# A change to a kernel

A Trainium2 kernel in raw Bass. Each change is traced through the code before it is run; then its result is given, and at the end why.

## The inputs

From the reference program:

~~~python
kernel_name = 'mk_dlrm_tower_d1_rec_r8_28bdd8'
~~~

The reference program's inputs, by name, type and shape:

~~~text
r_dense_t: float32 [512, 256]
ids: int32 [512, 26]
tbl_0: float32 [1250, 64]
tbl_1: float32 [12500, 64]
tbl_2: float32 [12500, 64]
tbl_3: float32 [1250, 64]
tbl_4: float32 [12500, 64]
tbl_5: float32 [1250, 64]
tbl_6: float32 [1250, 64]
tbl_7: float32 [1000, 64]
tbl_8: float32 [1250, 64]
tbl_9: float32 [1250, 64]
tbl_10: float32 [1000, 64]
tbl_11: float32 [1250, 64]
tbl_12: float32 [1250, 64]
tbl_13: float32 [1000, 64]
tbl_14: float32 [1000, 64]
tbl_15: float32 [125000, 64]
tbl_16: float32 [125000, 64]
tbl_17: float32 [1000, 64]
tbl_18: float32 [12500, 64]
tbl_19: float32 [1250, 64]
tbl_20: float32 [1250, 64]
tbl_21: float32 [1000, 64]
tbl_22: float32 [125000, 64]
tbl_23: float32 [12500, 64]
tbl_24: float32 [12500, 64]
tbl_25: float32 [1000, 64]
W_top1: float32 [768, 512]
b_top1: float32 [512]
W_top2: float32 [512, 256]
b_top2: float32 [256]
W_top3: float32 [256, 1]
L0_rec_Wd: float32 [128, 256]
L0_rec_gd: float32 [128]
L0_rec_bd: float32 [128]
L0_rec_Ws: float32 [128, 64]
L0_rec_gs: float32 [128]
L0_rec_bs: float32 [128]
L0_rec_Wsi: float32 [32, 26]
L0_rec_gsi: float32 [32]
L0_rec_bsi: float32 [32]
L0_rec_Wl: float32 [512, 528]
L0_rec_gl: float32 [512]
L0_rec_bl: float32 [512]
~~~

## The kernel

This version passes the check below. Parts that the changes do not touch are left out, as marked.

~~~python
from contextlib import ExitStack
import numpy as np
import concourse.bass as bass
from concourse import mybir
ALU = mybir.AluOpType
ACT = mybir.ActivationFunctionType
AX_X = mybir.AxisListType.X
F32 = mybir.dt.float32
BF16 = mybir.dt.bfloat16
I32 = mybir.dt.int32
P = 128
EPS = 1e-5
B = 512
NF = 26
D = 64
E = 128
PR = 32
DENSE = 256
OUT = 512
KEPT = 384
H1 = 512
H2 = 256
GROUP = 128
NG = B // GROUP
TILES = GROUP * NF // P
PAIRS = TILES // 2
HALF = TILES // 2
QS = 16
QUARTERS = GROUP // QS
BLOCKS = QUARTERS // 2
QUAD = 4 * D
ITEMS = 2 * PR + 3
SLOTS = QS // 4
NB = GROUP // 4
KC = PR // 8
ROW_ONE, ROW_S, ROW_XS = 32, 64, 96
ROWS_X = ROW_XS + 1
def span(k):
    return P * k // NF, (P * k + P - 1) // NF
SPANS = [span(k)[1] - span(k)[0] + 1 for k in range(HALF)]
AT = [sum(SPANS[:k]) for k in range(HALF)]
NSPAN = sum(SPANS)
def pieces(k):
    lo, hi = span(k)
    out = []
    for c in range(BLOCKS):
        a, b = max(lo, QS * c), min(hi, QS * c + QS - 1)
        if a <= b:
            out.append((c, (a - QS * c) * PR, (b - a + 1) * PR, (AT[k] + a - lo) * PR))
    return out
LAST_PAIR = [(QS * NF * (c + 1) - 1) // P for c in range(BLOCKS)]
FIRST_PAIR = [QS * NF * c // P for c in range(BLOCKS)]
STEPS = NG * PAIRS
QUADS = STEPS // 2
QUADS_AHEAD = 3
TICKS = 4
def pairs_at(tick, lag, n=STEPS):
    k, rest = divmod(tick - lag, TICKS)
    return [k] if rest == 0 and 0 <= k < n else []
def quads_at(tick, lag):
    return [k // 2 for k in pairs_at(tick, lag) if k % 2 == 0]
def blocks_at(tick, lag):
    return [BLOCKS * (k // PAIRS) + c for k in pairs_at(tick, lag) for c in range(BLOCKS) if LAST_PAIR[c] == k % PAIRS]
def groups_at(tick, lag, n=NG):
    return [g for g in range(n) if TICKS * PAIRS * (g + 1) + lag == tick]
def gram_entry(p, k):
    i, c = p % PR, KC * (p // PR) + k
    return None if i == c else (i, c) if i > c else (PR - 1 - i, PR - 1 - c)
STACKING = 16 * 4 * 4
ACT_PARTS = [(1, 1), (1, 2), (1, 3), (3, 2), (3, 3)]
POOL_PARTS = [(2, 0), (2, 1), (2, 2), (2, 3)]
DVE_PARTS = [(a, r) for a in range(4) for r in range(4) if (a, r) not in ACT_PARTS + POOL_PARTS]
EARLY = NB // 2
NTU, NPC = 2, 2
def wait_if_any(eng, semaphore, value):
    if value > 0:
        eng.wait_ge(semaphore, value)
def dlrm_tower(nc, t):
    ctx = ExitStack()
    with ctx:
        def sb(name, shape, dt=F32):
            return ctx.enter_context(nc.sbuf_tensor(name, shape, dt))
        def pb(name, shape):
            return ctx.enter_context(nc.psum_tensor(name, shape, F32))
        def sem(name):
            return ctx.enter_context(nc.semaphore(name))
        index_parts = sb("index_parts", [P, NG * TILES + HALF], I32)
        ids, bases = index_parts[:, 0:NG * TILES], index_parts[:, NG * TILES:]
        rows_at = sb("rows_at", [P, NG * TILES // HALF, HALF], I32)
        emb = sb("emb", [P, NG * TILES, D])
        embT = sb("embT", [P, 2, QUAD])
        prod = sb("prod", [P, 2, QUAD])
        u_sum = sb("u_sum", [P, 2, 4])
        u_ms = sb("u_ms", [P, 2, 4])
        u_sd = sb("u_sd", [P, 2, 4])
        u_r = sb("u_r", [P, 2, 4])
        cs = sb("cs", [P, 2, QS, PR])
        ysq = sb("ysq", [P, 2, QS, PR])
        y_ms = sb("y_ms", [P, 2, 2, QS])
        y_sd = sb("y_sd", [P, 2, 2, QS])
        y_r = sb("y_r", [P, 2, 2, QS])
        T = sb("T", [P, GROUP // 2, ITEMS])
        gram = sb("gram", [P, 2, ITEMS, NB])
        z = [sb(f"z{i}", [P, 2, 4, KC, NB]) for i in range(2)]
        zm = [sb(f"zm{i}", [P, KC, 4, NB]) for i in range(2)]
        zx = [sb(f"zx{i}", [P, 4, NB]) for i in range(2)]
        f_bn = sb("f_bn", [P, 6])
        f_mv = sb("f_mv", [P, 2])
        f_sd = sb("f_sd", [P, 1])
        f_r = sb("f_r", [P, 1])
        znorm = sb("znorm", [P, KEPT])
        zT = sb("zT", [P, KEPT // P, GROUP])
        dense1 = sb("dense1", [P, H1 // P, (NG - 1) * GROUP])
        h1 = sb("h1", [P, H1 // P, GROUP])
        h2 = sb("h2", [P, H2 // P, GROUP])
        y_row = sb("y_row", [1, B])
        wbd = sb("wbd", [P, NSPAN, PR])
        proj_w = sb("proj_w", [P, P + E])
        ident = proj_w[:, 0:P]
        wsT = proj_w[:, P:]
        wc = sb("wc", [P, P])
        mbd = sb("mbd", [P, P])
        wg = sb("wg", [P, E])
        comb_w = sb("comb_w", [P, HALF * PR + NSPAN + E + 2])
        wsi_rows = comb_w[:, 0:HALF * PR].rearrange("p (k c) -> p k c", c=PR)
        in_span = comb_w[:, HALF * PR:HALF * PR + NSPAN]
        gs_b = comb_w[:, HALF * PR + NSPAN:HALF * PR + NSPAN + E]
        gdbd = comb_w[:, HALF * PR + NSPAN + E:]
        wsi_m = sb("wsi_m", [P, HALF])
        ws_m = sb("ws_m", [P, 1])
        bias9 = sb("bias9", [P, E + PR])
        sel9 = sb("sel9", [P, 3, E + PR])
        part = sb("part", [P, 3, E + PR], BF16)
        rest = sb("rest", [P, 2, E + PR])
        chosen = sb("chosen", [P, 3, E + PR])
        acc9 = sb("acc9", [P, E + PR])
        bias_l = sb("bias_l", [P, E], BF16)
        bias_r = sb("bias_r", [P, QS, PR], BF16)
        wdT = sb("wdT", [P, DENSE // P, E])
        wd_m = sb("wd_m", [P, DENSE // P])
        denseT = sb("denseT", [P, DENSE // P, B])
        xsq = sb("xsq", [P, NG, E])
        x_ms = sb("x_ms", [P, NG])
        x_sd = sb("x_sd", [P, NG])
        x_r = sb("x_r", [P, NG])
        x_rows = sb("x_rows", [P, NG, E])
        xT = sb("xT", [P, B])
        xs = sb("xs", [P, NG, 4, NB])
        wl = sb("wl", [P, KC, OUT])
        wlx = sb("wlx", [PR, OUT])
        wl5 = sb("wl5", [P, OUT])
        gb = sb("gb", [P, 4, KC])
        gg = sb("gg", [P, 4, KC])
        sel = sb("sel", [P, 2, KC, PR])
        fold = sb("fold", [P, KC, ROWS_X])
        fold_b = sb("fold_b", [P, KC, PR])
        foldx = sb("foldx", [PR, ROWS_X])
        gbsi = sb("gbsi", [PR, 2])
        mask = sb("mask", [P, KC], I32)
        glbl = sb("glbl", [P, 2, KEPT // P])
        w1 = sb("w1", [P, (KEPT + DENSE) // P, H1])
        b1 = sb("b1", [P, H1 // P])
        w2 = sb("w2", [P, H1 // P, H2])
        b2 = sb("b2", [P, H2 // P])
        w3 = sb("w3", [P, H2 // P])
        ones = sb("ones", [P, P])
        eps = sb("eps", [P, 1])
        warm = sb("warm", [P, 1])
        TU = [pb(f"tu{i}", [P, 512]) for i in range(NTU)]
        PC = [pb(f"pc{i}", [P, QS, PR]) for i in range(NPC)]
        PY = [pb(f"py{i}", [P, QS, PR]) for i in range(2)]
        PZ = pb("pz", [P, 512])
        PZv = PZ[:, 0:SLOTS * ITEMS].rearrange("p (b c) -> p c b", c=ITEMS)
        PF = pb("pf", [P, 512])
        l_ids = sem("l_ids")
        l_proj = sem("l_proj")
        l_comb = sem("l_comb")
        l_nine = sem("l_nine")
        l_dense = sem("l_dense")
        l_late = sem("l_late")
        rows_ready = sem("rows_ready")
        gathered = [sem(f"gathered{pair}") for pair in range(STEPS)]
        consts_ready = sem("consts_ready")
        t_done = sem("t_done")
        wc_done = sem("wc_done")
        m_done = sem("m_done")
        v_done = sem("v_done")
        c_done = sem("c_done")
        y_done = sem("y_done")
        z_done = sem("z_done")
        f_done = sem("f_done")
        tz_done = sem("tz_done")
        m1_done = sem("m1_done")
        m2_done = sem("m2_done")
        m3_done = sem("m3_done")
        x_done = sem("x_done")
        sc_done = sem("sc_done")
        sc_ready = sem("sc_ready")
        xs_done = sem("xs_done")
        xt_done = sem("xt_done")
        w5_done = sem("w5_done")
        d1_done = sem("d1_done")
        embT_ready = sem("embT_ready")
        wc_ready = sem("wc_ready")
        mbd_ready = sem("mbd_ready")
        u_sd_ready = sem("u_sd_ready")
        cs_ready = sem("cs_ready")
        ysq_ready = sem("ysq_ready")
        y_sd_ready = sem("y_sd_ready")
        xcol_ready = sem("xcol_ready")
        gram_ready = sem("gram_ready")
        f_sd_ready = sem("f_sd_ready")
        zT_ready = sem("zT_ready")
        h1_ready = sem("h1_ready")
        h2_ready = sem("h2_ready")
        y_ready = sem("y_ready")
        x_ms_ready = sem("x_ms_ready")
        xT_ready = sem("xT_ready")
        x_sd_ready = sem("x_sd_ready")
        xs_ready = sem("xs_ready")
        zx_xs_ready = sem("zx_xs_ready")
        wl5_ready = sem("wl5_ready")
        d1_ready = sem("d1_ready")
        dve_setup = sem("dve_setup")
        wsT_ready = sem("wsT_ready")
        wbd_ready = sem("wbd_ready")
        wsi_ready = sem("wsi_ready")
        wd_ready = sem("wd_ready")
        bias_ready = sem("bias_ready")
        x_r_ready = sem("x_r_ready")
        x_rows_ready = sem("x_rows_ready")
        wl_ready = sem("wl_ready")
        fold_ready = sem("fold_ready")
        wg_ready = sem("wg_ready")
        multiplied = sem("multiplied")
        u_sum_ready = sem("u_sum_ready")
        u_ms_ready = sem("u_ms_ready")
        u_r_ready = sem("u_r_ready")
        scaled = sem("scaled")
        y_ms_ready = sem("y_ms_ready")
        y_r_ready = sem("y_r_ready")
        T_ready = sem("T_ready")
        f_bn_ready = sem("f_bn_ready")
        f_mv_ready = sem("f_mv_ready")
        f_r_ready = sem("f_r_ready")
        znorm_ready = sem("znorm_ready")
        h1_sum_ready = sem("h1_sum_ready")
        stacked = [sem(f"stacked{i}") for i in range(2)]
        late_stacked = sem("late_stacked")
        linear_ready = sem("linear_ready")
        turned = sem("turned")
        merged = sem("merged")
        stored = sem("stored")
        def f_bank(g):
            return PF if g < NG - 1 else PY[0][:, :, :].rearrange("p b c -> p (b c)")
        def folded(g, a, r, columns):
            at = PR * (a % 2) + KC * r
            of = gram[PR * a:PR * a + PR, g % 2, at:at + KC, columns]
            row, k, column = of.ap
            return bass.AP(of.tensor, of.offset, [row, (NB * (PR - KC - 2 * KC * r), 2), k, column])
        def layer1(g, m):
            return PF[:, P * m:P * m + P] if g < NG - 1 else [*TU, *(c[:, :, :].rearrange("p b c -> p (b c)") for c in PC)][m][:, 0:P]
        def layer2(g, m):
            return PF[:, P * m:P * m + P] if g < NG - 1 else [PF, PZ][m][:, 0:P]
        def layer3(g):
            return PF[0:1, 0:GROUP] if g < NG - 1 else TU[0][0:1, 0:GROUP]
        block = ctx.enter_context(nc.Block())
        @block.sync
        def _(sp):
            sp.dma_start(index_parts[:, :], t["index_parts"]).then_inc(l_ids, 16)
            sp.dma_start(proj_w[:, :], t["proj_w"]).then_inc(l_proj, 16)
            sp.wait_ge(l_ids, 16)
            sp.dma_start(bias9[:, 0:E], t["bs"].partition_broadcast(P)).then_inc(l_nine, 16)
            sp.dma_start(sel9[:, :, :], t["sel9"]).then_inc(l_nine, 16)
            sp.wait_ge(gathered[5], 32)
            for dst, src in ((wl, "wl"), (wlx, "wlx"), (gb, "gb"), (sel, "sel"), (gbsi, "gbsi"), (mask, "mask"),
                             (glbl, "glbl"), (w1, "w1"), (b1, "b1"), (w2, "w2"), (b2, "b2"), (w3, "w3")):
                sp.dma_start(dst[tuple(slice(None) for _ in dst.shape)], t[src]).then_inc(l_late, 16)
            def stack(g, samples):
                sp.wait_ge(gram_ready, g * QUARTERS + samples.stop // SLOTS)
                wait_if_any(sp, f_done, g - 1)
                for a in range(4):
                    for r in range(4):
                        sp.dma_start(z[g % 2][PR * r:PR * r + PR, :, a, :, samples], folded(g, a, r, samples)).then_inc(stacked[g % 2], 16)
            for g in range(NG - 1):
                stack(g, slice(0, NB))
            sp.wait_ge(y_ready, NG)
            sp.dma_start(t["out"].rearrange("b one -> one b"), y_row[:, :]).then_inc(stored, 16)
            sp.wait_ge(stored, 16)
        @block.gpsimd
        def _(pool):
            pool.memset(eps[:, :], EPS).then_inc(consts_ready, 1)
            pool.memset(ones[:, :], 1.0).then_inc(consts_ready, 1)
            pool.memset(mbd[:, :], 0.0).then_inc(consts_ready, 1)
            pool.memset(T[:, :, ITEMS - 1:ITEMS], 1.0).then_inc(consts_ready, 1)
            pool.memset(fold[:, :, :], 0.0).then_inc(consts_ready, 1)
            pool.memset(foldx[:, :], 0.0).then_inc(consts_ready, 1)
            for i in range(2):
                pool.memset(zx[i][:, :, :], 0.0).then_inc(consts_ready, 1)
            pool.wait_ge(consts_ready, 8)
            for i in range(2):
                pool.memset(zx[i][ROW_ONE:ROW_ONE + 1, :, :], 1.0).then_inc(consts_ready, 1)
            pool.wait_ge(consts_ready, 10)
            def gather(pairs):
                for pair in pairs:
                    g, j = divmod(pair, PAIRS)
                    if pair % 2 == 0:
                        wait_if_any(pool, t_done, pair // 2 + 1 - QUADS_AHEAD)
                    for half in range(2):
                        pool.indirect_dma_start(
                            emb[:, 2 * pair + half, :], None, t["tables"],
                            bass.IndirectOffsetOnAxis(ap=rows_at[:, 2 * g + half, j:j + 1], axis=0),
                        ).then_inc(gathered[pair], 16)
            pool.wait_ge(rows_ready, 1)
            gather(range(STEPS))
            last = NG - 1
            pool.wait_ge(gram_ready, NG * QUARTERS - QUARTERS // 2)
            pool.wait_ge(f_done, last - 1)
            for a in range(4):
                for r in range(4):
                    pool.tensor_copy(z[last % 2][PR * r:PR * r + PR, :, a, :, 0:EARLY], folded(last, a, r, slice(0, EARLY)))
            pool.wait_ge(gram_ready, NG * QUARTERS)
            for a, r in POOL_PARTS:
                i = pool.tensor_copy(z[last % 2][PR * r:PR * r + PR, :, a, :, EARLY:], folded(last, a, r, slice(EARLY, NB)))
            i.then_inc(late_stacked, 1)
        @block.tensor
        def _(pe):
            def transposes(i):
                for half in range(2):
                    pe.wait_ge(gathered[2 * i + half], 32)
                    if half == 0:
                        wait_if_any(pe, multiplied, i + 1 - NTU)
                    if half == 0 and i == 0:
                        pe.wait_ge(l_proj, 16)
                    if half == 0 and i == 1:
                        pe.wait_ge(mbd_ready, 1)
                    mm = pe.transpose(TU[i % NTU][:, P * half:P * half + P],
                                      emb[:, 4 * i + 2 * half:4 * i + 2 * half + 2, :].rearrange("p t d -> p (t d)"), ident)
                mm.then_inc(t_done, 1)
            def spread_products(i):
                pe.wait_ge(embT_ready, i + 1)
                if i == 0:
                    pe.wait_ge(mbd_ready, 1)
                for half in range(2):
                    mm = pe.matmul(TU[i % NTU][:, QUAD + P * half:QUAD + P * half + P],
                                   embT[:, i % 2, P * half:P * half + P], mbd[:, :], start=True, stop=True)
                mm.then_inc(v_done, 1)
            def combine(step):
                g, j = divmod(step, PAIRS)
                pe.wait_ge(scaled, (g * PAIRS + j) // 2 + 1)
                if g == 0:
                    pe.wait_ge(wbd_ready, j + 1)
                of = emb[:, 2 * (g * PAIRS + j):2 * (g * PAIRS + j) + 2, :].rearrange("p t d -> p (t d)")
                for c, col, n, at in pieces(j):
                    m = BLOCKS * g + c
                    first = j == FIRST_PAIR[c]
                    if first:
                        wait_if_any(pe, cs_ready, m + 1 - NPC)
                    mm = pe.matmul(PC[m % NPC][:, :, :].rearrange("p b c -> p (b c)")[:, col:col + n], of,
                                   wbd[:, :, :].rearrange("p b c -> p (b c)")[:, at:at + n],
                                   start=first, stop=col + n == QS * PR, skip_group_check=True)
                    if j == LAST_PAIR[c]:
                        mm.then_inc(c_done, 1)
            def project(m):
                pe.wait_ge(cs_ready, m + 1)
                wait_if_any(pe, T_ready, 2 * m)
                if m == 0:
                    pe.wait_ge(bias_ready, 1)
                    pe.wait_ge(wg_ready, 1)
                for half in range(2):
                    at = slice(D * half, D * half + D)
                    pe.matmul(PY[half][:, :, :].rearrange("p b c -> p (b c)"), bias_l[at, :],
                              bias_r[at, :, :].rearrange("p b c -> p (b c)"),
                              start=True, stop=False, skip_group_check=True)
                for half in range(2):
                    at = slice(D * half, D * half + D)
                    mm = pe.matmul(PY[half][:, :, :].rearrange("p b c -> p (b c)"), wg[at, :],
                                   cs[at, m % 2, :, :].rearrange("p b c -> p (b c)"),
                                   start=False, stop=True, skip_group_check=True)
                mm.then_inc(y_done, 1)
            def gram_products(m, half):
                pe.wait_ge(T_ready, 2 * m + half + 1)
                if m % BLOCKS == 0 and half == 0:
                    pe.wait_ge(xcol_ready, m // BLOCKS + 1)
                wait_if_any(pe, gram_ready, 2 * m + half)
                at = QS // 2 * (2 * (m % BLOCKS) + half)
                for b in range(SLOTS):
                    for h in range(2):
                        of = T[:, at + 2 * b + h, :]
                        mm = pe.matmul(PZ[2 * PR * h:2 * PR * h + 2 * PR, ITEMS * b:ITEMS * (b + 1)],
                                       of[:, 0:2 * PR], of, start=True, stop=True)
                mm.then_inc(z_done, 1)
            def flat_layer(g, k):
                if k == 0:
                    pe.wait_ge(merged, g + 1)
                    pe.wait_ge(zx_xs_ready, g + 1)
                    if g < NG - 1:
                        wait_if_any(pe, y_ready, g)
                    if g == 0:
                        pe.wait_ge(d1_ready, H1 // P)
                        pe.wait_ge(wl5_ready, 1)
                        pe.wait_ge(wl_ready, KC)
                if k < KC:
                    pe.matmul(f_bank(g)[:, :], zm[g % 2][:, k, :, :].rearrange("p a b -> p (a b)"), wl[:, k, :],
                              start=(k == 0), stop=False)
                else:
                    pe.wait_ge(linear_ready, g + 1)
                    pe.matmul(f_bank(g)[:, :], zx[g % 2][0:ROWS_X, :, :].rearrange("p a b -> p (a b)"), wl5[0:ROWS_X, :],
                              start=False, stop=True).then_inc(f_done, 1)
            def z_transposes(g):
                pe.wait_ge(znorm_ready, g + 1)
                for c in range(KEPT // P):
                    mm = pe.transpose(f_bank(g)[:, P * c:P * c + P], znorm[:, P * c:P * c + P], ident)
                mm.then_inc(tz_done, 1)
            def dense_layer(m):
                if m == 0:
                    pe.wait_ge(l_late, 16 * 12)
                    pe.wait_ge(wl5_ready, 1)
                wait_if_any(pe, d1_ready, m)
                for c in range(DENSE // P):
                    mm = pe.matmul(PF[:, 0:(NG - 1) * GROUP], w1[:, 3 + c, P * m:P * m + P], denseT[:, c, 0:(NG - 1) * GROUP],
                                   start=(c == 0), stop=(c == DENSE // P - 1))
                mm.then_inc(d1_done, 1)
            def mlp1(g, m):
                pe.wait_ge(zT_ready, g + 1)
                for c in range(3):
                    mm = pe.matmul(layer1(g, m), w1[:, c, P * m:P * m + P], zT[:, c, :], start=(c == 0), stop=(c == 2))
                if m == H1 // P - 1:
                    mm.then_inc(m1_done, 1)
            def mlp1_dense(g, m):
                for c in (3, 4):
                    pe.matmul(layer1(g, m), w1[:, c, P * m:P * m + P], denseT[:, c - 3, GROUP * g:GROUP * (g + 1)],
                              start=(c == 3), stop=False)
            def mlp1_rest(g, c):
                pe.wait_ge(zT_ready, g + c + 1)
                for m in range(H1 // P):
                    mm = pe.matmul(layer1(g, m), w1[:, c, P * m:P * m + P], zT[:, c, :], start=False, stop=(c == 2))
                    if c == KEPT // P - 1:
                        mm.then_inc(m1_done, 1)
# ... lines 440 to 454 left out
            def mlp3(g):
                pe.wait_ge(h2_ready, g + 1)
                for c in range(H2 // P):
                    mm = pe.matmul(layer3(g), w3[:, c:c + 1], h2[:, c, :],
                                   start=(c == 0), stop=(c == H2 // P - 1))
                mm.then_inc(m3_done, 1)
            def bias_sums():
                pe.wait_ge(consts_ready, 2)
                pe.wait_ge(wsi_ready, 1)
                pe.matmul(PZ[:, 0:PR], ones[0:NF, :], wsi_rows[0:NF, 0, :], start=True, stop=True).then_inc(sc_done, 1)
            def spread_matrix():
                pe.wait_ge(l_proj, 16)
                pe.wait_ge(wsT_ready, 1)
                pe.transpose(TU[1][:, 0:P], wsT, ident).then_inc(wc_done, 1)
                pe.wait_ge(wc_ready, 1)
                pe.matmul(TU[1][:, P:2 * P], wc[:, :], wc[:, :], start=True, stop=True).then_inc(m_done, 1)
            def x_projected():
                pe.wait_ge(wd_ready, 1)
                pe.wait_ge(l_dense, 32)
                for g in range(NG):
                    for c in range(DENSE // P):
                        mm = pe.matmul(PF[:, E * g:E * g + E], denseT[:, c, GROUP * g:GROUP * (g + 1)], wdT[:, c, :],
                                       start=(c == 0), stop=(c == DENSE // P - 1))
                mm.then_inc(x_done, 1)
            def x_transposes():
                pe.wait_ge(x_rows_ready, 1)
                for g in range(NG):
                    mm = pe.transpose(PF[:, GROUP * g:GROUP * (g + 1)], x_rows[:, g, :], ident)
                mm.then_inc(xt_done, 1)
            def x_sums():
                pe.wait_ge(xT_ready, 1)
                pe.matmul(PF[0:1, :], ones[:, 0:1], xT[:, :], start=True, stop=True).then_inc(xs_done, 1)
            def folded_weights():
                pe.wait_ge(fold_ready, 1)
                pe.wait_ge(xs_ready, 1)
                for k in range(KC):
                    pe.matmul(PF[0:ROWS_X, :], fold[:, k, :], wl[:, k, :], start=(k == 0), stop=False)
                pe.matmul(PF[0:ROWS_X, :], foldx[:, :], wlx[:, :], start=False, stop=True).then_inc(w5_done, 1)
# ... lines 493 to 542 left out
            spread_products(QUADS - 9)
            combine(STEPS - 20)
            spread_products(QUADS - 8)
            gram_products(end - 7, 0)
            project(end - 6)
            mlp2(last - 3)
            combine(STEPS - 19)
            combine(STEPS - 18)
            combine(STEPS - 17)
            gram_products(end - 7, 1)
            mlp3(last - 3)
# ... lines 554 to 560 left out
            spread_products(QUADS - 6)
            combine(STEPS - 16)
            flat_layer(last - 2, 1)
            combine(STEPS - 15)
            flat_layer(last - 2, 2)
            transposes(QUADS - 5)
            combine(STEPS - 14)
            flat_layer(last - 2, 3)
            flat_layer(last - 2, 4)
            combine(STEPS - 13)
            gram_products(end - 5, 0)
            project(end - 4)
# ... lines 573 to 579 left out
            mlp1(last - 2, 3)
            combine(STEPS - 12)
            combine(STEPS - 11)
            transposes(QUADS - 3)
            gram_products(end - 4, 0)
            spread_products(QUADS - 4)
            gram_products(end - 4, 1)
            combine(STEPS - 10)
            spread_products(QUADS - 3)
            project(end - 3)
            mlp2(last - 2)
            transposes(QUADS - 2)
            combine(STEPS - 9)
            combine(STEPS - 8)
            combine(STEPS - 7)
            spread_products(QUADS - 2)
            mlp3(last - 2)
            project(end - 2)
            gram_products(end - 3, 0)
            combine(STEPS - 6)
            transposes(QUADS - 1)
            combine(STEPS - 5)
            combine(STEPS - 4)
            gram_products(end - 3, 1)
            spread_products(QUADS - 1)
            combine(STEPS - 3)
            gram_products(end - 2, 0)
            project(end - 1)
# ... lines 608 to 610 left out
            flat_layer(last - 1, 2)
            combine(STEPS - 2)
            flat_layer(last - 1, 3)
            combine(STEPS - 1)
            flat_layer(last - 1, 4)
            project(end)
# ... lines 617 to 643 left out
        def _(act):
# ... lines 645 to 649 left out
            def spread_matrix():
                act.wait_ge(wc_done, 1)
                act.activation(wc[:, :], TU[1][:, 0:P], ACT.Copy, scale=float(E) ** -0.5).then_inc(wc_ready, 1)
                act.wait_ge(m_done, 1)
                act.wait_ge(consts_ready, 3)
                act.activation(mbd[0:D, 0:D], TU[1][0:D, P:P + D], ACT.Copy)
                act.activation(mbd[D:P, D:P], TU[1][D:P, P + D:2 * P], ACT.Copy).then_inc(mbd_ready, 1)
            def embT_copy(i):
                act.wait_ge(t_done, i + 1)
                act.activation(embT[:, i % 2, :], TU[i % NTU][:, 0:QUAD], ACT.Copy).then_inc(embT_ready, 1)
            def u_spread(i):
                act.wait_ge(u_ms_ready, i + 1)
                act.activation(u_sd[:, i % 2, :], u_ms[:, i % 2, :], ACT.Sqrt).then_inc(u_sd_ready, 1)
            def c_copy(m):
                act.wait_ge(c_done, m + 1)
                wait_if_any(act, y_done, m - 1)
                act.activation(cs[:, m % 2, :, :], PC[m % NPC][:, :, :], ACT.Copy).then_inc(cs_ready, 1)
            def y_square(m):
                act.wait_ge(y_done, m + 1)
                for half in range(2):
                    act.activation(ysq[:, half, :, :], PY[half][:, :, :], ACT.Square,
                                   scale=float(PR) ** -0.5).then_inc(ysq_ready, 1)
            def y_spread(m):
                act.wait_ge(y_ms_ready, 2 * m + 2)
                act.activation(y_sd[:, m % 2, :, :], y_ms[:, m % 2, :, :], ACT.Sqrt, bias=eps[:, :]).then_inc(y_sd_ready, 1)
            def gram_copy(m, half):
                g, q = m // BLOCKS, 2 * (m % BLOCKS) + half
                act.wait_ge(z_done, 2 * m + half + 1)
                wait_if_any(act, stacked[g % 2], STACKING * (g // 2))
                act.activation(gram[:, g % 2, :, SLOTS * q:SLOTS * (q + 1)], PZv,
                               ACT.Copy).then_inc(gram_ready, 1)
            def x_columns(g):
                wait_if_any(act, z_done, g * QUARTERS)
                act.activation(T[:, :, 2 * PR:2 * PR + 2].rearrange("p (b h) s -> p b h s", h=2),
                               xT[:, GROUP * g:GROUP * (g + 1)].rearrange("p (h s b) -> p b h s", h=2, s=2), ACT.Copy).then_inc(xcol_ready, 1)
            def x_sums_copy(g):
                act.wait_ge(consts_ready, 10)
                act.wait_ge(xs_ready, 1)
                wait_if_any(act, f_done, g - 1)
                act.activation(zx[g % 2][ROW_XS:ROW_XS + 1, :, :].rearrange("p a b -> p (a b)"),
                               xs[ROW_XS:ROW_XS + 1, g, :, :].rearrange("p a b -> p (a b)"),
                               ACT.Copy).then_inc(zx_xs_ready, 1)
            def f_spread(g):
                act.wait_ge(f_mv_ready, g + 1)
                act.activation(f_sd[:, :], f_mv[:, 1:2], ACT.Sqrt, bias=eps[:, :]).then_inc(f_sd_ready, 1)
            def z_scaled(g):
                act.wait_ge(l_late, 16 * 12)
                act.wait_ge(tz_done, g + 1)
                for c in range(KEPT // P):
                    a = act.activation(zT[:, c, :], f_bank(g)[:, P * c:P * c + P], ACT.Identity, scale=glbl[:, 0, c:c + 1], bias=glbl[:, 1, c:c + 1])
                    if g == NG - 1 or c == KEPT // P - 1:
                        a.then_inc(zT_ready, 1)
            def dense_copy(m):
                if m == 0:
                    act.wait_ge(l_late, 16 * 12)
                act.wait_ge(d1_done, m + 1)
                act.activation(dense1[:, m, :], PF[:, 0:(NG - 1) * GROUP], ACT.Identity, bias=b1[:, m:m + 1]).then_inc(d1_ready, 1)
            def h1_relu(g):
                if g < NG - 1:
                    act.wait_ge(h1_sum_ready, g + 1)
                    act.activation(h1[:, :, :], h1[:, :, :], ACT.Relu).then_inc(h1_ready, 1)
                else:
                    for m in range(H1 // P):
                        act.wait_ge(m1_done, g + m + 1)
                        act.activation(h1[:, m, :], layer1(g, m), ACT.Relu, bias=b1[:, m:m + 1]).then_inc(h1_ready, 1)
            def scale_wl(k):
                act.wait_ge(w5_done, 1)
                act.wait_ge(fold_ready, 1)
                act.activation(wl[:, k, :], wl[:, k, :], ACT.Copy, scale=gg[:, 0, k:k + 1]).then_inc(wl_ready, 1)
            def h2_relu(g):
                act.wait_ge(m2_done, g + 1)
                for m in range(H2 // P):
                    a = act.activation(h2[:, m, :], layer2(g, m), ACT.Relu, bias=b2[:, m:m + 1])
                a.then_inc(h2_ready, 1)
            def y_copy(g):
                act.wait_ge(m3_done, g + 1)
                act.activation(y_row[0:1, GROUP * g:GROUP * (g + 1)], layer3(g),
                               ACT.Copy).then_inc(y_ready, 1)
            def xs_copy():
                act.wait_ge(xs_done, 1)
                act.activation(xs[ROW_XS:ROW_XS + 1, :, :, :].rearrange("p g a b -> p (g a b)"), PF[0:1, :],
                               ACT.Copy).then_inc(xs_ready, 1)
            def wl5_copy():
                act.wait_ge(w5_done, 1)
                act.activation(wl5[0:ROWS_X, :], PF[0:ROWS_X, :], ACT.Copy).then_inc(wl5_ready, 1)
            def late_stack(g, samples):
                act.wait_ge(gram_ready, QUARTERS * (g + 1))
                for a, r in ACT_PARTS:
                    i = act.activation(z[g % 2][PR * r:PR * r + PR, :, a, :, samples], folded(g, a, r, samples), ACT.Copy)
                i.then_inc(late_stacked, 1)
            def x_spread():
                act.wait_ge(x_done, 1)
                for g in range(NG):
                    a = act.activation(xsq[:, g, :], PF[:, E * g:E * g + E], ACT.Square, scale=float(E) ** -0.5,
                                       accum_out=x_ms[:, g:g + 1])
                a.then_inc(x_ms_ready, 1)
                act.wait_ge(x_ms_ready, 1)
                act.activation(x_sd[:, :], x_ms[:, :], ACT.Sqrt, bias=eps[:, :]).then_inc(x_sd_ready, 1)
            def x_scaled():
                act.wait_ge(l_comb, 16)
                act.wait_ge(xt_done, 1)
                act.activation(xT[:, :], PF[:, :], ACT.Identity, scale=gdbd[:, 0:1],
                               bias=gdbd[:, 1:2]).then_inc(xT_ready, 1)
# ... lines 753 to 858 left out
            gram_copy(end, 1)
            late_stack(last, slice(EARLY, NB))
            h1_relu(last - 1)
            f_spread(last)
# ... lines 863 to 868 left out
        @block.vector
        def _(dve):
            steps = [0]
            def chain(ins):
                steps[0] += 1
                ins.then_inc(dve_setup, 1)
                dve.wait_ge(dve_setup, steps[0])
            def bias_parts():
                dve.wait_ge(l_nine, 32)
                dve.wait_ge(l_comb, 16)
                dve.wait_ge(sc_done, 1)
                chain(dve.tensor_copy(bias9[:, E:], PZ[:, 0:PR]))
                chain(dve.tensor_copy(part[:, 0, :], bias9[:, :]))
                chain(dve.tensor_tensor(rest[:, 0, :], bias9[:, :], part[:, 0, :], ALU.subtract))
                chain(dve.tensor_copy(part[:, 1, :], rest[:, 0, :]))
                chain(dve.tensor_tensor(rest[:, 1, :], rest[:, 0, :], part[:, 1, :], ALU.subtract))
                chain(dve.tensor_copy(part[:, 2, :], rest[:, 1, :]))
                chain(dve.tensor_tensor(chosen[:, :, :], part[:, :, :], sel9[:, :, :], ALU.mult))
                chain(dve.tensor_reduce(acc9[:, :], chosen[:, :, :].rearrange("p i w -> p w i"), AX_X, ALU.add))
                chain(dve.tensor_copy(bias_l[:, :], acc9[:, 0:E]))
                dve.tensor_copy(bias_r[:, :, :], acc9[:, E:].unsqueeze(1).to_broadcast([P, QS, PR])).then_inc(bias_ready, 1)
            def place(k):
                if k == 0:
                    dve.wait_ge(wsi_ready, 1)
                n = SPANS[k]
                dve.tensor_tensor(wbd[:, AT[k]:AT[k] + n, :], wsi_rows[:, k, :].unsqueeze(1).to_broadcast([P, n, PR]),
                                  in_span[:, AT[k]:AT[k] + n].unsqueeze(2).to_broadcast([P, n, PR]),
                                  ALU.mult).then_inc(wbd_ready, 1)
            def x_normalised():
                dve.wait_ge(x_sd_ready, 1)
                dve.reciprocal(x_r[:, :], x_sd[:, :]).then_inc(x_r_ready, 1)
                dve.wait_ge(x_r_ready, 1)
                dve.tensor_tensor(x_rows[:, :, :], PF[:, :].rearrange("p (g e) -> p g e", e=E),
                                  x_r[:, :].unsqueeze(2).to_broadcast([P, NG, E]), ALU.mult).then_inc(x_rows_ready, 1)
            def fold_weights():
                dve.wait_ge(l_late, 16 * 12)
                dve.wait_ge(consts_ready, 10)
                ga, gB, ba, bB = (gb[:, i, :] for i in range(4))
                chain(dve.tensor_tensor(gg[:, 0, :], ga, gB, ALU.mult))
                chain(dve.tensor_tensor(gg[:, 1, :], ga, bB, ALU.mult))
                chain(dve.tensor_tensor(gg[:, 2, :], gB, ba, ALU.mult))
                chain(dve.tensor_tensor(gg[:, 3, :], ba, bB, ALU.mult))
                chain(dve.tensor_tensor(fold_b[:, :, :], sel[:, 1, :, :],
                                        gg[:, 2, :].unsqueeze(2).to_broadcast([P, KC, PR]), ALU.mult))
                to = fold[:, :, ROW_S:ROW_S + PR]
                chain(dve.tensor_tensor(to, sel[:, 0, :, :], gg[:, 1, :].unsqueeze(2).to_broadcast([P, KC, PR]), ALU.mult))
                chain(dve.tensor_tensor(to, to, fold_b[:, :, :], ALU.add))
                chain(dve.tensor_scalar(fold[:, :, ROW_ONE:ROW_ONE + 1], gg[:, 3, :].unsqueeze(2), float(E), None,
                                        ALU.mult))
                chain(dve.tensor_scalar(foldx[:, 0:PR], ident[0:PR, 0:PR], gbsi[:, 0:1], None, ALU.mult))
                dve.tensor_copy(foldx[:, ROW_XS:ROW_XS + 1], gbsi[:, 1:2]).then_inc(fold_ready, 1)
            def first_layer_sums(g):
                dve.wait_ge(m1_done, g + 1)
                dve.wait_ge(d1_ready, H1 // P)
                wait_if_any(dve, m2_done, g)
                dve.tensor_tensor(h1[:, :, :], PF[:, :].rearrange("p (m b) -> p m b", b=GROUP),
                                  dense1[:, :, GROUP * g:GROUP * (g + 1)], ALU.add).then_inc(h1_sum_ready, 1)
            def centre_ws():
                dve.wait_ge(l_proj, 16)
                chain(dve.tensor_reduce(ws_m[:, :], wsT, AX_X, ALU.add))
                chain(dve.tensor_scalar(ws_m[:, :], ws_m[:, :], -1.0 / E, None, ALU.mult))
                dve.tensor_tensor(wsT, wsT, ws_m[:, :].to_broadcast([P, E]), ALU.add).then_inc(wsT_ready, 1)
            def centre_wsi():
                dve.wait_ge(l_comb, 16)
                chain(dve.tensor_reduce(wsi_m[:, :], wsi_rows, AX_X, ALU.add))
                chain(dve.tensor_scalar(wsi_m[:, :], wsi_m[:, :], -1.0 / PR, None, ALU.mult))
                dve.tensor_tensor(wsi_rows, wsi_rows, wsi_m[:, :].unsqueeze(2).to_broadcast([P, HALF, PR]),
                                  ALU.add).then_inc(wsi_ready, 1)
            def centre_wd():
                dve.wait_ge(l_dense, 32)
                chain(dve.tensor_reduce(wd_m[:, :], wdT[:, :, :], AX_X, ALU.add))
                chain(dve.tensor_scalar(wd_m[:, :], wd_m[:, :], -1.0 / E, None, ALU.mult))
                dve.tensor_tensor(wdT[:, :, :], wdT[:, :, :], wd_m[:, :].unsqueeze(2).to_broadcast([P, DENSE // P, E]),
                                  ALU.add).then_inc(wd_ready, 1)
            def gamma_weights():
                dve.wait_ge(wsT_ready, 1)
                dve.wait_ge(l_comb, 16)
                dve.tensor_tensor(wg[:, :], wsT, gs_b, ALU.mult).then_inc(wg_ready, 1)
            def u_sums(i):
                dve.wait_ge(v_done, i + 1)
                dve.tensor_tensor(prod[:, i % 2, :], TU[i % NTU][:, QUAD:2 * QUAD],
                                  emb[:, 4 * i:4 * i + 4, :].rearrange("p t d -> p (t d)"), ALU.mult).then_inc(multiplied, 1)
                dve.wait_ge(multiplied, i + 1)
                dve.tensor_reduce(u_sum[:, i % 2, :], prod[:, i % 2, :].rearrange("p (t d) -> p t d", d=D), AX_X,
                                  ALU.add).then_inc(u_sum_ready, 1)
                dve.wait_ge(u_sum_ready, i + 1)
                dve.tensor_scalar(u_ms[:, i % 2, :], u_sum[:, i % 2, :], 0.0, EPS, ALU.max, ALU.add).then_inc(u_ms_ready, 1)
            def scale_rows(i):
                dve.wait_ge(u_sd_ready, i + 1)
                dve.reciprocal(u_r[:, i % 2, :], u_sd[:, i % 2, :]).then_inc(u_r_ready, 1)
                dve.wait_ge(u_r_ready, i + 1)
                rows = emb[:, 4 * i:4 * i + 4, :]
                dve.tensor_tensor(rows, rows, u_r[:, i % 2, :].unsqueeze(2).to_broadcast([P, 4, D]),
                                  ALU.mult).then_inc(scaled, 1)
            def y_sums(m):
                for half in range(2):
                    dve.wait_ge(ysq_ready, 2 * m + half + 1)
                    dve.tensor_reduce(y_ms[:, m % 2, half, :], ysq[:, half, :, :], AX_X, ALU.add).then_inc(y_ms_ready, 1)
            def normalise(m):
                dve.wait_ge(y_sd_ready, m + 1)
                dve.reciprocal(y_r[:, m % 2, :, :], y_sd[:, m % 2, :, :]).then_inc(y_r_ready, 1)
                dve.wait_ge(y_r_ready, m + 1)
                at = QS * (m % BLOCKS)
                for half in range(2):
                    to = T[:, at + QS // 2 * half:at + QS // 2 * (half + 1), 0:2 * PR].rearrange("p b (s c) -> p b s c", s=2)
                    dve.tensor_tensor(to, PY[half][:, :, :].rearrange("p (b s) c -> p b s c", s=2),
                                      y_r[:, m % 2, half, :].rearrange("p (b s) -> p b s", s=2).unsqueeze(3)
                                      .to_broadcast([P, QS // 2, 2, PR]), ALU.mult).then_inc(T_ready, 1)
            def merge(g):
                if g < NG - 1:
                    dve.wait_ge(stacked[g % 2], STACKING * (g // 2 + 1))
                else:
                    dve.wait_ge(late_stacked, 3)
                dve.stream_shuffle(zm[g % 2][:, ::-1, :, :].rearrange("p k a b -> p a k b"), z[g % 2][:, 1, :, :, :],
                                   [PR - 1 - i for i in range(PR)]).then_inc(turned, 1)
                dve.wait_ge(turned, g + 1)
                dve.copy_predicated(zm[g % 2][:, :, :, :], mask[:, :].unsqueeze(2).unsqueeze(3).to_broadcast([P, KC, 4, NB]),
                                    z[g % 2][:, 0, :, :, :].rearrange("p a k b -> p k a b")).then_inc(merged, 1)
            def late_stack(g, samples):
                dve.wait_ge(gram_ready, QUARTERS * (g + 1))
                for a, r in DVE_PARTS:
                    i = dve.tensor_copy(z[g % 2][PR * r:PR * r + PR, :, a, :, samples], folded(g, a, r, samples))
                i.then_inc(late_stacked, 1)
            def z_stats(g):
                dve.wait_ge(f_done, g + 1)
                dve.bn_stats(f_bn[:, :], f_bank(g)[:, :]).then_inc(f_bn_ready, 1)
                dve.wait_ge(f_bn_ready, g + 1)
                dve.bn_aggr(f_mv[:, :], f_bn[:, :]).then_inc(f_mv_ready, 1)
            def z_normalised(g):
                dve.wait_ge(f_sd_ready, g + 1)
                dve.reciprocal(f_r[:, :], f_sd[:, :]).then_inc(f_r_ready, 1)
                dve.wait_ge(f_r_ready, g + 1)
                dve.tensor_scalar(znorm[:, :], f_bank(g)[:, 0:KEPT], f_mv[:, 0:1], f_r[:, :],
                                  ALU.subtract, ALU.mult).then_inc(znorm_ready, 1)
            def linear_features(g, a):
                if a == 0:
                    dve.wait_ge(gram_ready, (g + 1) * QUARTERS)
                    wait_if_any(dve, f_done, g - 1)
                of = gram[PR * a:PR * a + PR, g % 2, :, :]
                dve.tensor_copy(zx[g % 2][0:PR, a, :], of[:, 2 * PR + a % 2, :])
                i = dve.tensor_copy(zx[g % 2][ROW_S:ROW_S + PR, a, :], of[:, ITEMS - 1, :])
                if a == 3:
                    i.then_inc(linear_ready, 1)
            dve.wait_ge(l_ids, 16)
            dve.tensor_tensor(rows_at[:, :, :], ids.rearrange("p (h k) -> p h k", k=HALF),
                              bases.unsqueeze(1).to_broadcast([P, NG * TILES // HALF, HALF]),
                              ALU.add).then_inc(rows_ready, 1)
            for tick in range(-23, 129):
                for i in quads_at(tick, -15):
                    u_sums(i)
                if tick == -3:
                    bias_parts()
                for m in blocks_at(tick, -1):
                    y_sums(m)
                for k in pairs_at(tick, -18, HALF):
                    place(k)
                for g in groups_at(tick, 68):
                    first_layer_sums(g)
                if tick == -10:
                    x_normalised()
                if tick == -23:
                    centre_ws()
                for g in groups_at(tick, 6):
                    linear_features(g, 0)
                for g in groups_at(tick, 44):
                    z_stats(g)
                if tick == -18:
                    centre_wd()
                for g in groups_at(tick, 32):
                    merge(g)
                if tick == 6:
                    fold_weights()
                for g in groups_at(tick, 7):
                    linear_features(g, 1)
                for g in groups_at(tick, 44):
                    z_normalised(g)
                for g in groups_at(tick, 9):
                    linear_features(g, 2)
                if tick == -19:
                    centre_wsi()
                for g in groups_at(tick, 10):
                    linear_features(g, 3)
                if tick == -3:
                    gamma_weights()
                for i in quads_at(tick, -12):
                    scale_rows(i)
                for m in blocks_at(tick, 2):
                    normalise(m)
            last = NG - 1
            end = BLOCKS * NG - 1
            normalise(end - 6)
            u_sums(QUADS - 8)
            merge(last - 2)
            scale_rows(QUADS - 8)
            y_sums(end - 5)
            u_sums(QUADS - 7)
            u_sums(QUADS - 6)
            scale_rows(QUADS - 7)
            normalise(end - 5)
            scale_rows(QUADS - 6)
            z_stats(last - 2)
            z_normalised(last - 2)
            u_sums(QUADS - 5)
            y_sums(end - 4)
            normalise(end - 4)
            first_layer_sums(last - 2)
            scale_rows(QUADS - 5)
            u_sums(QUADS - 4)
            linear_features(last - 1, 0)
            u_sums(QUADS - 3)
            scale_rows(QUADS - 4)
            y_sums(end - 3)
            linear_features(last - 1, 1)
            normalise(end - 3)
            u_sums(QUADS - 2)
            scale_rows(QUADS - 3)
            scale_rows(QUADS - 2)
            y_sums(end - 2)
            normalise(end - 2)
            linear_features(last - 1, 2)
            merge(last - 1)
# ... lines 1090 to 1097 left out
            normalise(end)
            late_stack(last, slice(EARLY, NB))
            merge(last)
            linear_features(last, 0)
# ... lines 1102 to 1107 left out
def layouts(inputs):
# ... lines 1109 to 1114 left out
    half, c, b, s = np.meshgrid(np.arange(2), np.arange(BLOCKS), np.arange(SLOTS), np.arange(4), indexing="ij")
    order = (NB * s + SLOTS * (2 * c + half) + b).reshape(-1)
    ids = a["ids"].reshape(NG, GROUP, NF)[:, order].reshape(NG * TILES, P).T
    out["index_parts"] = np.concatenate([ids, base[row % NF].reshape(HALF, P).T], axis=1)
# ... lines 1119 to 1125 left out
    out["comb_w"] = np.concatenate([wsi_rows.reshape(P, HALF * PR), in_span, np.tile(a["L0_rec_gs"], (P, 1)),
# ... lines 1127 to 1159 left out
def kernel(**inputs):
    import concourse.bacc as bacc
    from concourse.bass_utils import run_bass_kernel_spmd
    nc = bacc.Bacc("TRN2", target_bir_lowering=False, num_devices=1)
    arrays = {f"{k}_dram": v for k, v in layouts(inputs).items()}
    t = {k[:-5]: nc.dram_tensor(k, v.shape, mybir.dt.from_np(v.dtype), kind="ExternalInput").ap()
         for k, v in arrays.items()}
    t["out"] = nc.dram_tensor("y_dram", (B, 1), F32, kind="ExternalOutput").ap()
    dlrm_tower(nc, t)
    r = run_bass_kernel_spmd(nc, [arrays], core_ids=[0])
    return r.results[0]["y_dram"]
~~~

## The check

Each version is built for the chip and then run in the instruction-level simulator with its race detector on. The run must end, and the outputs must be finite and agree with the reference within bounds. A version can fail by a data race, a semaphore race, a deadlock, NaN or inf, wrong values, a read of memory that it has not written, or a refusal by the build. The simulator fills memory that was never written with NaN and refuses most reads of bytes that still belong to an earlier tile.

## Change 1, to the kernel above

~~~diff
--- before.py
+++ after.py
@@ -67,6 +67,7 @@
     i, c = p % PR, KC * (p // PR) + k
     return None if i == c else (i, c) if i > c else (PR - 1 - i, PR - 1 - c)
 STACKING = 16 * 4 * 4
+SP_BLOCKS = [(0, 1, 2, 3), (0, 1, 2, 3), (0, 1)]
 ACT_PARTS = [(1, 1), (1, 2), (1, 3), (3, 2), (3, 3)]
 POOL_PARTS = [(2, 0), (2, 1), (2, 2), (2, 3)]
 DVE_PARTS = [(a, r) for a in range(4) for r in range(4) if (a, r) not in ACT_PARTS + POOL_PARTS]
@@ -246,6 +247,7 @@
         znorm_ready = sem("znorm_ready")
         h1_sum_ready = sem("h1_sum_ready")
         stacked = [sem(f"stacked{i}") for i in range(2)]
+        pool_stacked = sem("pool_stacked")
         late_stacked = sem("late_stacked")
         linear_ready = sem("linear_ready")
         turned = sem("turned")
@@ -279,7 +281,7 @@
             def stack(g, samples):
                 sp.wait_ge(gram_ready, g * QUARTERS + samples.stop // SLOTS)
                 wait_if_any(sp, f_done, g - 1)
-                for a in range(4):
+                for a in SP_BLOCKS[g]:
                     for r in range(4):
                         sp.dma_start(z[g % 2][PR * r:PR * r + PR, :, a, :, samples], folded(g, a, r, samples)).then_inc(stacked[g % 2], 16)
             for g in range(NG - 1):
@@ -314,6 +316,12 @@
             pool.wait_ge(rows_ready, 1)
             gather(range(STEPS))
             last = NG - 1
+            pool.wait_ge(gram_ready, last * QUARTERS)
+            pool.wait_ge(f_done, last - 2)
+            for a in (2, 3):
+                for r in range(4):
+                    i = pool.tensor_copy(z[(last - 1) % 2][PR * r:PR * r + PR, :, a, :, :], folded(last - 1, a, r, slice(0, NB)))
+            i.then_inc(pool_stacked, 1)
             pool.wait_ge(gram_ready, NG * QUARTERS - QUARTERS // 2)
             pool.wait_ge(f_done, last - 1)
             for a in range(4):
@@ -976,7 +984,9 @@
                                       .to_broadcast([P, QS // 2, 2, PR]), ALU.mult).then_inc(T_ready, 1)
             def merge(g):
                 if g < NG - 1:
-                    dve.wait_ge(stacked[g % 2], STACKING * (g // 2 + 1))
+                    dve.wait_ge(stacked[g % 2], STACKING * (g // 2) + 16 * 4 * len(SP_BLOCKS[g]))
+                    if g == NG - 2:
+                        dve.wait_ge(pool_stacked, 1)
                 else:
                     dve.wait_ge(late_stacked, 3)
                 dve.stream_shuffle(zm[g % 2][:, ::-1, :, :].rearrange("p k a b -> p a k b"), z[g % 2][:, 1, :, :, :],
~~~

### Trace

1. The diff, hunk by hunk.
- Hunk 1 adds `SP_BLOCKS`, three tuples indexed by group: four, four and two values of `a`.
- Hunk 2 adds the semaphore `pool_stacked`.
- Hunk 3 makes `stack` on the sync queue loop over `SP_BLOCKS[g]`, touching `z[g % 2]`, `gram` and `stacked[g % 2]`.
- Hunk 4 adds two waits and eight `pool.tensor_copy` on GpSimd, from `gram` to `z[(last - 1) % 2]`, with one increment of `pool_stacked`.
- Hunk 5 changes the `stacked` threshold in `merge` and adds a wait on `pool_stacked` for `g == NG - 2`.

2. Constants. NG = 4, QS = 16, QUARTERS = 8, BLOCKS = 4, SLOTS = 4, NB = 32, KC = 4, PAIRS = 13, STEPS = 52, QUADS = 26, STACKING = 256, `last` = 3, `end` = 15. `SP_BLOCKS` has three entries and `for g in range(NG - 1)` visits 0, 1, 2. `merge` indexes it only under `if g < NG - 1`. Indices stay inside. One more semaphore joins 52 `gathered` ones and about eighty others, below the 256 on the core, of which some are reserved.

3. Do the `stacked` counts still match? Each DMA adds 16.
- Group 0: 4 × 4 DMAs, `stacked[0]` reaches 256; `merge(0)` waits for 0 + 16·4·4 = 256.
- Group 1: `stacked[1]` reaches 256; `merge(1)` waits for 256.
- Group 2: 2 × 4 DMAs add 128, so `stacked[0]` reaches 384; `merge(2)` waits for 256·1 + 16·4·2 = 384, the full total.

The other printed waiter is `wait_if_any(act, stacked[g % 2], STACKING * (g // 2))`. For g = 2 it wants `stacked[0]` at 256 and for g = 3 `stacked[1]` at 256, both produced by groups whose stacking is still whole. No printed line asks for 512.

4. Can group 2's increments meet a wait meant for group 0? The group 2 DMAs issue only after `gram_ready` reaches 16 + 8 = 24 and `f_done` reaches 1. A `gram_ready` of 24 means every `gram_copy` of group 2 has already passed its wait at 256. An `f_done` of 1 follows `pe.wait_ge(merged, g + 1)`, so `merge(0)` is past its own wait. DMA increments arrive in parts, as the DMA page warns, but both waits ask for the full sum of everything issued so far. The thresholds are unambiguous.

5. Is `gram` complete when GpSimd reads it? `pool.wait_ge(gram_ready, last * QUARTERS)` waits for 24. ScalarE increments once per `gram_copy`, so 24 covers quarters 0 to 7 of groups 0, 1 and 2. The read is `folded(2, a, r, slice(0, 32))`, in `gram[:, 0]`. The last writers of those bytes are quarters 16 to 23, all counted. `pool_stacked` does not guard a later overwrite of `gram[:, 0]`, so is there one? Group 3 writes `gram[:, 1]`, and there is no group 4. That also explains why `gram_copy` needs no new wait.

6. Is `z[0]` free to be written? `(last - 1) % 2` is 0. Its previous contents were group 0's, read by the shuffle and the predicated copy in `merge(0)`. `copy_predicated` waits for `turned`, which the shuffle increments on completion, and itself increments `merged`. PE's `flat_layer(0, 0)` waits for `merged` at 1, and `flat_layer(0, 4)` increments `f_done` to 1. GpSimd waits with `pool.wait_ge(f_done, last - 2)`, that is 1. The sync queue uses the same value, `g - 1` = 1. The old DMA writes of group 0 precede `merge(0)` through its wait on 256, so write after write is ordered too.

7. Do GpSimd and the sync DMAs overlap inside `z[0]`? DMAs for group 2 write `a` = 0 and 1; the copies write `a` = 2 and 3, with every `r`. The partitions coincide but dim 2 of `[P, 2, 4, KC, NB]` differs. A plane of one `a` is 4 × 32 = 128 elements. For `a` = 1 the elements are 128–255 and 640–767; for `a` = 2 they are 256–383 and 768–895. The spans interleave and no byte is shared. The union over a = 0..3 and r = 0..3 fills all 128 partitions and every column, so `merge(2)` meets no byte left from group 0.

8. Are the operands legal and right? Input partitions are 64–95 or 96–127, output partitions start at 32r. Start partitions of input and output differ. The untouched early loop on this engine copies all (a, r) between the same partition starts, so the form itself is exercised; only the column range grows from 16 to 32. The pattern is partition, 2, 4, 32 on both sides.

For r = 0, `at` = 32·(a % 2) and the step between halves is 32·28 = 896 elements, giving items 0–3 and 28–31. For r = 3 the step is 32·4 = 128, giving items 12–15 and 16–19. The step stays positive and the last item index for a = 3 is 32 + 31 = 63, below ITEMS = 67. `folded` is the function the removed DMAs used, so the values are theirs. Both ends are fp32 SBUF, and the copies do not touch PSUM.

9. Does a single increment on the last copy cover the seven before it? The GPSIMD page says consecutive Pool instructions are no barrier between cores, but each core takes them in order, and an instruction completes only when all eight cores report, idle ones through a dummy request. So the eighth copy's completion means each core has done its share of the earlier seven. None of the eight reads what another wrote. Thus `pool_stacked` at 1 covers all eight, and VectorE consumes it with `dve.wait_ge(pool_stacked, 1)` before the shuffle.

10. Could the added wait close a cycle? VectorE reaches `merge(last - 1)` after `normalise(end - 2)`, that is block 13. GpSimd needs `gram_ready` 24, the second half of block 11, whose `T_ready` comes from `normalise(end - 4)`, earlier on VectorE. PE issues `gram_products(end - 4, 1)` before `flat_layer(last - 1, ...)`.

GpSimd must also have issued every gather. The last pair group, 50, waits for `t_done` at 25 + 1 − 3 = 23, which is `transposes(22)`, QUADS − 4. That one waits for `multiplied` at 21, from `u_sums(20)`, QUADS − 6, well ahead of `merge(last - 1)`. Of the merges, `f_done` at 1 needs only `merge(0)`. ScalarE's `gram_copy` of block 11 asks for `stacked[0]` at 256, already discussed. Part of the ScalarE and PE order is left out, but nothing printed makes block 11 wait for `merge(2)`.

11. What becomes of GpSimd's neighbours? After the new copies come the unchanged waits for `gram_ready` 28 and `f_done` 2. `f_done` 2 is group 1's flat layer, independent of `merge(2)`. The following copies write `z[1]`, a different tensor. The three increments of `late_stacked` are unchanged, since the new copies use a separate semaphore. No later gather exists to be delayed.

12. Forecast. Counts, coverage, ordering and progress all close. The riskiest new access is the GpSimd write of `z[0]` planes 2 and 3 beside the sync DMAs and before the VectorE shuffle; `pool.wait_ge(f_done, last - 2)` closes its start and `dve.wait_ge(pool_stacked, 1)` closes its end. The version is expected to pass, with the left-out instruction order as the remaining doubt.

Verdict before the run: it passes the check (chance of passing: 94 in 100).

### Result

The version failed with a data race.

~~~text
RaceCondition: Serialization hazard (Pool instruction with Q7 core 4 reading SBUF partitions 64-79 then Pool instruction with Q7 core 0 reading SBUF partitions 64-79): the earlier instruction completes at semaphore $155 >= 32 and engine Pool has only waited for $155 >= 0 when the current instruction issues; two Q7 cores both reading, or both writing, the same 16 SBUF partitions at the same time can corrupt data and hang the Pool engine (seen on trn2 hardware). Make the Pool engine wait for the earlier instruction's completion before it issues the current one.
Earlier instruction:
I-447 :  PL DMACopy out=[dt.float32@emb_set+6208:[[6656, 128], [1, 64]]] in=[dt.float32@tables_dram_set:[[64, 469500], [1, 64]], dt.int32@rows_at_set+100:[[104, 128], [1, 1]], R[Pool_last_index_445]] queue=qPoolDynamic mode=Copy oob_is_err=True cce_op=AluOpType.bypass single_packet=False ant_dge_precooked=False  update:S[gathered48]+=16
Current instruction:
I-469 :  PL TensorCopy wait:S[f_done]>=1 out=[dt.float32@z0_set+256:[[1024, 32], [512, 2], [1, 128]]] in=[dt.float32@gram_set+274432:[[4288, 32], [896, 2], [1, 128]]] 
~~~

## Trying a fix

The message pairs the second gather of pair 48, complete at `gathered48` 32, with the first new copy. The gather reads `rows_at` on 128 partitions from 0, so Q7 core 4 reads 64-79. The copy for a = 2, r = 0 reads `gram` from partition 64, so core 0 reads 64-79. `gram_ready` 24 comes after `gram_products(end - 4, 1)`, which PE issues after `transposes(QUADS - 3)`; that covers gathers only to pair 47. The old first wait, 28, lies behind `transposes(QUADS - 1)` and covers all 52 pairs. The line `pool.wait_ge(gram_ready, last * QUARTERS)` therefore admits the new copies too early. A repair must order pairs 48 to 51 before them. Waiting on their own semaphores does that directly and leaves the copies where they are.

~~~diff
--- before.py
+++ after.py
@@ -318,4 +318,6 @@
             last = NG - 1
             pool.wait_ge(gram_ready, last * QUARTERS)
+            for pair in range(STEPS - 4, STEPS):
+                pool.wait_ge(gathered[pair], 32)
             pool.wait_ge(f_done, last - 2)
             for a in (2, 3):
~~~

Each pair has two gathers of 16, so 32 is its full count, and pairs to 47 are covered through PE. The eight copies all read and write each quadrant with cores 0 and 1, as do the later Pool copies, so they add no core clash. The waits follow every gather; the last needs `t_done` 23, which does not depend on `merge(last - 1)`, so no cycle appears. A hidden second fault is the remaining risk, a small one. Chance of passing: 93 in 100.

The patched version passed the check.

The run confirms that with pairs 48 to 51 awaited at 32 the race is gone and the build, counts and values hold; the patched version was not run on a chip. The patch cures the fault and keeps all eight copies on GpSimd. It gives up only their overlap with the last four pairs' gathers. No other printed Pool copy needs mending, since the later ones follow these waits.

## Why change 1 failed

In a Pool compute instruction the Q7 cores are counted from the operand's start partition, so a copy that starts at partition 64 and a gather that starts at 0 read the same 16 partitions through different cores. The message supplies the rule that the earlier one must have completed. Before the change no Pool line waited for `gathered`; PE's order gave the proof through `gram_ready` at 28. A chip can be harmed: the message reports that the hazard can corrupt data and hang the engine on trn2.

The trace in hindsight. Step 10 came nearest. It says "GpSimd must also have issued every gather" and then follows only the waits that let gathers issue, as a question of progress. Whether gathers were still in flight beside the new copies was never asked. Step 11 repeats the gap with "No later gather exists to be delayed": it looks after the copies, while the neighbour that mattered stood just before them, `gather(range(STEPS))`.

Step 8 accepted the form as exercised and claimed that "only the column range grows from 16 to 32". The wait also fell from 28 to 24, which the patched version makes good with its waits on `gathered`.

Step 9 checked cores only among the eight copies, not against the preceding gathers. Step 12 therefore concluded wrongly that "ordering" closes, and it named the write of `z[0]` as the riskiest access, where the failing access was the read of `gram`. A harmless slip in step 8: input and output start partitions do not differ for (a, r) = (2, 2) and (3, 3). The counts in steps 3, 6 and 7 hold.

To carry over. When two Pool instructions read, or both write, the same 16 SBUF partitions through different Q7 cores, the later one must wait for the earlier one's completion, directly or through another engine; for a gather that is its full completion count. Check this again when an instruction moves to a place behind a weaker wait, as a copy from partition 64 did here behind gathers from partition 0.
